# A change to a kernel

A Trainium2 kernel in raw Bass. Each change is traced through the code before it is run; then its result is given, and at the end why.

## The inputs

From the reference program:

~~~python
kernel_name = 'mk_cond_resid_d1_seqx_r4_ac04f9'
~~~

The reference program's inputs, by name, type and shape:

~~~text
x: float32 [32, 64, 1024]
cond_512: float32 [32, 128]
L0_cond_weights: float32 [4, 64, 64, 3]
L0_cond_biases: float32 [4, 64]
L0_cond_mod_w: float32 [4, 64, 128]
L0_cond_mod_b: float32 [4, 64]
~~~

## The kernel

This version passes the check below. Parts that the changes do not touch are left out, as marked.

~~~python
from contextlib import ExitStack
import concourse.bass as bass
from concourse import mybir
F32 = mybir.dt.float32
F32R = mybir.dt.float32r
ACT = mybir.ActivationFunctionType
ALU = mybir.AluOpType
AX_X = mybir.AxisListType.X
P = 128
PASSES = ((0, 0), (0, 1), (1, 0))
V_S0, V_A0, V_B0, V_E1, V_E2, V_D3, V_C, V_SB1, V_SB2, NVEC = range(10)
def modulated_conv_kernel(nc, x, cond, weights, biases, mod_w, mod_b, out):
    B, C, L = x.shape
    LAYERS, _, _, K = weights.shape
    STYLE = cond.shape[1]
    PAIRS = B // 2
    HALF = L // 2
    SCALE2 = 1.0 / (C * K * K)
    SCALE = float(SCALE2 ** 0.5)
    EPS = 1e-8
    BP = B + 2
    XW = L + 12
    NXS = HALF + 6
    NJ = (HALF + 4) // 2
    NM = HALF - 2
    NR, NA, NH = 5, 4, 7
    EDGE = 3
    ctx = ExitStack()
    with ctx:
        def sb(name, shape, dt=F32):
            return ctx.enter_context(nc.sbuf_tensor(name, shape, dt))
        def ps(name, shape):
            return ctx.enter_context(nc.psum_tensor(name, shape, F32))
        def sem(name):
            return ctx.enter_context(nc.semaphore(name))
        def per_slot(make, name, *a):
            return [make(f"{name}{s}", *a) for s in range(2)]
        ident = sb("ident", [P, P])
        wn = sb("wn", [C, LAYERS, C, K])
# ... lines 40 to 46 left out
        style = sb("style", [P, LAYERS, B])
        style2 = sb("style2", [P, LAYERS, B])
        wsq = sb("wsq", [C, LAYERS, C, K])
        wsum = sb("wsum", [C, LAYERS, C])
        wsumT = sb("wsumT", [C, LAYERS, 2, C])
        dt_ = sb("dt_", [P, LAYERS, B])
        dq = sb("dq", [P, LAYERS, B])
        dr = sb("dr", [P, LAYERS, B])
        da = sb("da", [P, LAYERS, B])
        dm = sb("dm", [P, LAYERS, B])
        vec = sb("vec", [P, NVEC, BP])
        blur = sb("blur", [C, 2, 8, C])
        F_st = sb("F_st", [P, 3, C])
        V_st = sb("V_st", [P, 2, P])
        V_hl = sb("V_hl", [P, 2, 2, P], F32R)
        G_mv = sb("G_mv", [P, NA, C])
        w0T = sb("w0T", [P, K, C])
        w0_st = sb("w0_st", [P, 2, P])
        sqrt_warm = sb("sqrt_warm", [P, 1])
        w0_hl = sb("w0_hl", [P, 2, 2, P], F32R)
        y_st = sb("y_st", [C, 6, C])
        z_st = sb("z_st", [P, 3, P])
        o_st = sb("o_st", [P, 3, C])
        xe = sb("xe", [C, 2, B, 8])
        xse = sb("xse", [C, 2, B, 8])
        x0e = sb("x0e", [C, 2, B, 7])
        ye = sb("ye", [P, 2, B, 6])
        ze = sb("ze", [P, 2, B, 5])
        yc = sb("yc", [P, B])
        zc = sb("zc", [P, B])
        oe = sb("oe", [C, B, 2, EDGE])
# ... lines 78 to 87 left out
        p_l0 = per_slot(ps, "p_l0", [P, 2, 512])
        p_out = per_slot(ps, "p_out", [P, 512])
        p_R = ps("p_R", [P, 512])
        p_H = ps("p_H", [P, 512])
        zeroed = sem("zeroed")
        ident_made = sem("ident_made")
        w_loaded = sem("w_loaded")
        mw_loaded = sem("mw_loaded")
        cond_loaded = sem("cond_loaded")
        b_loaded = sem("b_loaded")
        e_loaded = sem("e_loaded")
        x_loaded = [per_slot(sem, f"x_loaded{par}_") for par in range(2)]
        put = {n: sem(f"put_{n}") for n in ("styleT", "w02T", "wsumT", "style", "demod", "GT", "FT",
                                            "x0e", "ye", "ze", "oe", "zc", "oc")}
        copied = {n: sem(f"copied_{n}") for n in ("styleT", "w0_st", "w0h", "G_mv", "F_st", "rest")}
        made = {n: sem(f"made_{n}") for n in ("wsum", "wsumT", "style2", "blur", "dt", "s0", "vec", "V", "w0l", "y_st",
                                              "zc", "xse", "x0e", "ye", "ze", "yc", "c", "oe")}
        dve_step = sem("dve_step")
        act_step = sem("act_step")
        sqrt_done = sem("sqrt_done")
# ... lines 108 to 117 left out
        R_evac = per_slot(sem, "R_evac")
# ... lines 119 to 126 left out
        def wait(eng, s, value):
            if not isinstance(value, int) or value > 0:
                eng.wait_ge(s, value)
        def col(v, n, lo=0, hi=P):
            return vec[lo:hi, v, bass.ds(n, 1)]
        block = ctx.enter_context(nc.Block())
        @block.gpsimd
        def _(pool):
            pool.dma_start(cn[:], cond).then_inc(cond_loaded, 16)
            pool.dma_start(bn[:, 0, :], mod_b).then_inc(b_loaded, 16)
            pool.dma_start(bn[:, 1, :], biases).then_inc(b_loaded, 16)
            for par in range(2):
                for s in range(2):
                    pool.memset(xin[par][s][:, 0:2], 0.0).then_inc(zeroed, 1)
                    pool.memset(xin[par][s][:, L:XW], 0.0).then_inc(zeroed, 1)
            pool.memset(ident[:], 0.0).then_inc(zeroed, 1)
            pool.wait_ge(zeroed, 9)
            pool.affine_select(out=ident[:], in_=ident[:], compare_op=ALU.not_equal, fill=1.0, base=0,
                               pattern=[[-1, P]], channel_multiplier=1).then_inc(ident_made, 1)
            for t in (w0_st, V_st, vec, blur, xe, z_st, x0e, ye, ze):
                pool.memset(t[:], 0.0).then_inc(zeroed, 1)
            count = 18
            for s in range(2):
                for rows, block in ((slice(0, C), NH), (slice(C, P), 0)):
                    pool.wait_ge(zeroed, count)
                    pool.memset(H_st[s][rows, :, block, :].bitcast(F32), 0.0).then_inc(zeroed, 1)
                    count += 1
            pool.wait_ge(zeroed, count)
            pool.wait_ge(made["oe"], 1)
            def put_edges(p):
                for s in range(2):
                    wait(pool, stored[s], 16 * p)
                    n = p * 2 + s
                    pool.tensor_copy(ot[s][:, 0:EDGE], oe[:, bass.ds(n, 1), 0, :].rearrange("c a n -> c (a n)"))\
                        .then_inc(edge_put[s], 1)
                    pool.tensor_copy(ot[s][:, L - EDGE:L], oe[:, bass.ds(n, 1), 1, :].rearrange("c a n -> c (a n)"))\
                        .then_inc(edge_put[s], 1)
# ... lines 164 to 167 left out
        def _(sp):
            sp.dma_start(mwn[:], mod_w.rearrange("(t l) c s -> (l c) t s", t=2)).then_inc(mw_loaded, 16)
            sp.dma_start(wn[:], weights.rearrange("l o i k -> o l i k")).then_inc(w_loaded, 16)
            def load(s, p, par):
                n = p * 2 + s
                wait(sp, xl_made[s], p - 1)
                wait(sp, xr_made[s], p - 1)
                src = x[bass.ds(n, 1), :, :].rearrange("a c l -> (a c) l")
                sp.dma_start(xin[par][s][0:C, 2:2 + L], src).then_inc(x_loaded[par][s], 16)
                sp.dma_start(xin[par][s][C:P, 1:1 + L], src).then_inc(x_loaded[par][s], 16)
            def place_H(p):
                wait(sp, Hl_made, p + 1)
                wait(sp, main_done[1], p)
                sp.dma_start(H_st[1][0:C, :, 0:NH, :].bitcast(F32), H_hl[C:P].bitcast(F32)).then_inc(H_placed[1], 16)
                sp.dma_start(H_st[1][C:P, :, 1:NH + 1, :].bitcast(F32), H_hl[C:P].bitcast(F32)).then_inc(H_placed[1], 16)
            def store(s, p):
                n = p * 2 + s
                wait(sp, out_made[s], 2 * (p + 1))
                wait(sp, edge_put[s], 2 * (p + 1))
                dst = out[bass.ds(n, 1), :, :].rearrange("a c l -> (a c) l")
                sp.dma_start(dst, ot[s][:]).then_inc(stored[s], 16)
            sp.wait_ge(zeroed, 8)
            load(0, 0, 0)
            load(1, 0, 0)
            load(0, 1, 1)
            load(1, 1, 1)
            sp.wait_ge(zeroed, 14)
            sp.dma_start(xe[:, 0, :, 1:8], x[:, :, 0:7].rearrange("b c n -> c b n")).then_inc(e_loaded, 16)
            sp.dma_start(xe[:, 1, :, 0:7], x[:, :, L - 7:L].rearrange("b c n -> c b n")).then_inc(e_loaded, 16)
            place_H(0)
            def turn(p, par):
                load(0, p + 2, par)
                store(0, p)
                load(1, p + 2, par)
                place_H(p + 1)
                store(1, p)
# ... lines 204 to 214 left out
            for s in range(2):
                sp.wait_ge(stored[s], 16 * PAIRS)
        @block.tensor
        def _(pe):
            pe.wait_ge(ident_made, 1)
            pe.wait_ge(mw_loaded, 16)
            pe.wait_ge(cond_loaded, 16)
            for t in range(2):
                pe.transpose(p_l0[0][:, 0, t * P:(t + 1) * P], mwn[:, t, :], ident[:])
            pe.transpose(p_l0[0][:, 0, 2 * P:2 * P + B], cn[:], ident[0:B, 0:B]).then_inc(put["styleT"], 1)
            pe.wait_ge(b_loaded, 32)
            for j in range(2):
                b0 = LAYERS * B + j * LAYERS
                for h in range(2):
                    pe.matmul(p_l0[0][h * C:(h + 1) * C, 1, b0:b0 + LAYERS], bn[:, j, :], ident[0:LAYERS, 0:LAYERS],
                              start=True, stop=True)
            pe.wait_ge(copied["styleT"], 1)
            for l in range(LAYERS):
                ins = pe.matmul(p_l0[0][:, 1, l * B:(l + 1) * B], mwT[:, l].rearrange("p a c -> p (a c)"), cT[:],
                                start=True, stop=True)
            ins.then_inc(put["style"], 1)
            pe.wait_ge(w_loaded, 16)
            for l in (0, 2):
                for k in range(K):
                    c0 = (l // 2 * K + k) * C
                    for h in range(2):
                        ins = pe.matmul(p_out[0][h * C:(h + 1) * C, c0:c0 + C], wn[:, l, :, k], ident[0:C, 0:C],
                                        start=True, stop=True)
            ins.then_inc(put["w02T"], 1)
            pe.wait_ge(made["wsum"], 1)
            for l in range(LAYERS):
                ins = pe.transpose(p_l0[1][0:C, 0, l * C:(l + 1) * C], wsum[:, l, :], ident[0:C, 0:C])
            ins.then_inc(put["wsumT"], 1)
            pe.wait_ge(made["wsumT"], 1)
            pe.wait_ge(made["style2"], 1)
            for l in range(LAYERS):
                ins = pe.matmul(p_l0[1][:, 1, l * B:(l + 1) * B], wsumT[:, l].rearrange("p a c -> p (a c)"),
                                style2[0:C, l, :], start=True, stop=True)
            ins.then_inc(put["demod"], 1)
            pe.wait_ge(made["blur"], 1)
            for m in range(NA):
                k0 = (NA - 1 - m) * C
                pe.transpose(p_out[1][:, k0:k0 + C], blur[:, 1, 2 * m:2 * m + 2, :].rearrange("p t i -> p (t i)"),
                             ident[0:C, 0:C])
            for m in range(3):
                k0 = (NA + m) * C
                ins = pe.transpose(p_out[1][:, k0:k0 + C],
                                   blur[:, 1, 2 * m + 1:2 * m + 3, :].rearrange("p t i -> p (t i)"),
                                   ident[0:C, 0:C])
            ins.then_inc(put["GT"], 1)
            for m in range(3):
                ins = pe.transpose(p_R[:, m * C:(m + 1) * C],
                                   blur[:, 0, 2 * m + 1:2 * m + 3, :].rearrange("p t i -> p (t i)"),
                                   ident[0:C, 0:C])
            ins.then_inc(put["FT"], 1)
            def compose_R(s, p):
                wait(pe, Al_made[s], p + 1)
                if s == 0:
                    wait(pe, R_evac[1], p)
                else:
                    wait(pe, R_evac[0], p + 1)
                for q, (a, b) in enumerate(PASSES):
                    for st in range(2):
                        ins = pe.matmul(p_R[:, st * C:(st + NA) * C], V_hl[:, a, st, :],
                                        A_sb[s][:, b].rearrange("p a c -> p (a c)"),
                                        start=(q == 0 and st == 0), stop=(q == 2 and st == 1),
                                        skip_group_check=True)
                ins.then_inc(R_done[s], 1)
            def compose_H(p):
                wait(pe, Hl_made, p)
                wait(pe, R_evac[0], p + 1)
                wait(pe, R_evac[1], p + 1)
                for c in range(3):
                    for s in range(2):
                        ins = pe.matmul(p_H[s * C:(s + 1) * C, c * C:(c + NR) * C], F_st[:, c, :],
                                        R_sb[s][:].rearrange("p a c -> p (a c)"), start=(c == 0), stop=(c == 2),
                                        skip_group_check=True)
                ins.then_inc(H_done, 1)
            def layer0(s, p):
                wait(pe, xl_made[s], p + 1)
                wait(pe, x0_evac[s], p)
                for bank in range(2):
                    for q, (a, b) in enumerate(PASSES):
                        for st in range(2):
                            e0 = bank * NJ + st
                            ins = pe.matmul(p_l0[s][:, bank, 0:NJ], w0_hl[:, a, st, :], xs[s][:, b, e0:e0 + NJ],
                                            start=(q == 0 and st == 0), stop=(q == 2 and st == 1))
                ins.then_inc(l0_done[s], 1)
            def main(s, p):
                if s == 0:
                    wait(pe, H_placed[0], 2 * (p + 1))
                else:
                    wait(pe, H_placed[1], 32 * (p + 1))
                wait(pe, x0l_made[s], p + 1)
                wait(pe, out_made[s], 2 * p)
                for q, (a, b) in enumerate(PASSES):
                    for t in range(4):
                        blk = NH - 1 - 2 * t
                        ins = pe.matmul(p_out[s][:, 0:NM],
                                        H_st[s][:, a, blk:blk + 2, :].rearrange("p a c -> p (a c)"),
                                        x0[s][:, b, t:t + NM], start=(q == 0 and t == 0), stop=(q == 2 and t == 3))
                ins.then_inc(main_done[s], 1)
            pe.wait_ge(made["w0l"], 1)
            pe.wait_ge(made["style2"], 1)
            pe.wait_ge(copied["styleT"], 1)
            layer0(0, 0)
            pe.wait_ge(made["dt"], 1)
            layer0(1, 0)
            pe.wait_ge(made["V"], 1)
            pe.wait_ge(copied["F_st"], 1)
            compose_R(0, 0)
            compose_R(1, 0)
            compose_H(0)
            pe.wait_ge(copied["rest"], 1)
            pe.wait_ge(made["yc"], 1)
            for k in range(3):
                ins = pe.matmul(p_out[1][:, 0:B], z_st[:, k, :], yc[:], start=(k == 0), stop=(k == 2))
            ins.then_inc(put["zc"], 1)
            compose_R(0, 1)
            pe.wait_ge(made["zc"], 1)
            for k in range(3):
                ins = pe.matmul(p_out[1][0:C, 0:B], o_st[:, k, :], zc[:], start=(k == 0), stop=(k == 2))
            ins.then_inc(put["oc"], 1)
            layer0(0, 1)
            pe.wait_ge(zeroed, 22)
            p_e = p_l0[1][:, 0]
            def edge_x0():
                pe.wait_ge(made["xse"], 1)
                pe.wait_ge(x0_evac[1], 1)
                for k in range(K):
                    ins = pe.matmul(p_e[0:C, 0:2 * B * 6], w0T[0:C, k, :], xse[:, :, :, k:k + 6],
                                    start=(k == 0), stop=(k == K - 1))
                ins.then_inc(put["x0e"], 1)
            def edge_y():
                pe.wait_ge(made["x0e"], 1)
                for k in range(K):
                    c = 4 - 2 * k
                    ins = pe.matmul(p_e[:, 0:2 * B * 5], y_st[:, c:c + 2, :].rearrange("p a c -> p (a c)"),
                                    x0e[:, :, :, k:k + 5], start=(k == 0), stop=(k == K - 1))
                ins.then_inc(put["ye"], 1)
            def edge_z():
                pe.wait_ge(made["ye"], 1)
                for k in range(3):
                    ins = pe.matmul(p_e[:, 0:2 * B * 4], z_st[:, k, :], ye[:, :, :, k:k + 4],
                                    start=(k == 0), stop=(k == 2))
                ins.then_inc(put["ze"], 1)
            def edge_out():
                pe.wait_ge(made["ze"], 1)
                for k in range(3):
                    ins = pe.matmul(p_e[0:C, 0:2 * B * EDGE], o_st[:, k, :], ze[:, :, :, k:k + EDGE],
                                    start=(k == 0), stop=(k == 2))
                ins.then_inc(put["oe"], 1)
            def turn(p):
                compose_R(0, p + 1)
                main(0, p)
                compose_R(1, p + 1)
                layer0(0, p + 1)
                compose_H(p + 1)
                main(1, p)
                layer0(1, p + 1)
# ... lines 375 to 379 left out
            edge_z()
            pe.wait_ge(made["c"], 1)
            main(1, 0)
            edge_out()
            pe.wait_ge(made["oe"], 1)
            layer0(1, 1)
            with pe.Fori(1, PAIRS - 1) as p:
                turn(p)
            main(0, PAIRS - 1)
            main(1, PAIRS - 1)
        @block.scalar
        def _(act):
            def copy(o, a, signal=act_step):
                act.activation(o, a, ACT.Copy).then_inc(signal, 1)
            act.wait_ge(zeroed, 1)
            act.activation(sqrt_warm[:], xin[0][0][:, 0:1], ACT.Sqrt)
            act.wait_ge(put["styleT"], 1)
            copy(cT[:], p_l0[0][:, 0, 2 * P:2 * P + B])
            for h in range(2):
                copy(mwT[:, :, h, :], p_l0[0][:, 0, 0:2 * P].rearrange("p (l c) -> p l c", c=C),
                     copied["styleT"] if h else act_step)
            act.wait_ge(zeroed, 10)
            act.wait_ge(put["w02T"], 1)
            wT = p_out[0][:, 0:3 * C].rearrange("p (k c) -> p k c", c=C)
            copy(w0_st[0:C, 0, 0:C], wT[0:C, 0])
# ... lines 405 to 408 left out
            copy(w0_st[C:P, 1, C:P], wT[C:P, 2], copied["w0_st"])
            act.wait_ge(copied["w0_st"], 1)
            copy(w0_hl[:, 0], w0_st[:], copied["w0h"])
            def split_x(s, p, par, use):
                wait(act, x_loaded[par][s], 32 * (use + 1))
                wait(act, l0_done[s], p)
                act.activation(xs[s][:, 0, 0:NXS - 1], xin[par][s][:, 0:2 * NXS - 2:2], ACT.Copy,
                               scale=col(V_S0, p * 2 + s)).then_inc(xh_made[s], 1)
            def make_A(s, p):
                wait(act, R_done[s], p)
                act.activation(A_sb[s][:, 0], G_mv[:], ACT.Copy, scale=col(V_E2, p * 2 + s)).then_inc(Ah_made[s], 1)
            def evac_R(s, p):
                wait(act, R_done[s], p + 1)
                wait(act, H_done, p)
                act.activation(R_sb[s][:].rearrange("p a c -> p (a c)"), p_R[:, 0:NR * C], ACT.Copy,
                               scale=col(V_E1, p * 2 + s)).then_inc(R_evac[s], 1)
            def evac_x0(s, p):
                wait(act, l0_done[s], p + 1)
                wait(act, x0l_made[s], p)
                n = p * 2 + s
                act.activation(x0f[s][:], p_l0[s][:, :, 0:NJ], ACT.Identity, scale=col(V_A0, n),
                               bias=col(V_B0, n)).then_inc(x0_evac[s], 1)
            def evac_H(p):
                wait(act, H_done, p + 1)
                wait(act, H_placed[0], 2 * p)
                wait(act, H_placed[1], 32 * p)
                act.activation(H_hl[:, 0], p_H[:, 0:NH * C].rearrange("p (a c) -> p a c", c=C), ACT.Copy)\
                   .then_inc(Hh_made, 1)
            def residual(s, p, par):
                wait(act, out_made[s], 2 * (p - 1))
                act.activation(xr[par][s][:], xin[par][s][0:C, 2:2 + L], ACT.Identity, bias=col(V_C, p * 2 + s, 0, C))\
                   .then_inc(xr_made[s], 1)
            act.wait_ge(made["s0"], 1)
            split_x(0, 0, 0, 0)
            act.wait_ge(made["dt"], 1)
            act.activation(dq[:], dt_[:], ACT.Sqrt).then_inc(sqrt_done, 1)
            split_x(1, 0, 0, 0)
            act.wait_ge(put["GT"], 1)
            act.activation(G_mv[:], p_out[1][:, 0:NA * C].rearrange("p (a c) -> p a c", c=C), ACT.Copy,
                           scale=0.125).then_inc(copied["G_mv"], 1)
            act.wait_ge(put["FT"], 1)
            act.activation(F_st[:], p_R[:, 0:3 * C].rearrange("p (a c) -> p a c", c=C), ACT.Copy,
                           scale=0.25).then_inc(copied["F_st"], 1)
            act.wait_ge(made["vec"], 1)
            act.wait_ge(copied["G_mv"], 1)
            make_A(0, 0)
            make_A(1, 0)
            evac_x0(0, 0)
            evac_R(0, 0)
            make_A(0, 1)
            evac_x0(1, 0)
            evac_R(1, 0)
            make_A(1, 1)
            act.wait_ge(zeroed, 15)
            act.activation(o_st[:], p_out[1][:, NA * C:(NA + 3) * C].rearrange("p (a c) -> p a c", c=C), ACT.Copy,
                           scale=0.125).then_inc(act_step, 1)
            copy(w0T[:], wT)
            w2T = p_out[0][:, 3 * C:6 * C].rearrange("p (k c) -> p k c", c=C)
            copy(z_st[C:P, 0, 0:C], w2T[C:P, 0])
            copy(z_st[0:C, 1, 0:C], w2T[0:C, 1])
            copy(z_st[0:C, 1, C:P], w2T[0:C, 0])
            copy(z_st[C:P, 1, 0:C], w2T[C:P, 2])
            copy(z_st[C:P, 1, C:P], w2T[C:P, 1])
            copy(z_st[0:C, 2, C:P], w2T[0:C, 2], copied["rest"])
            split_x(0, 1, 1, 0)
            evac_H(0)
            evac_R(0, 1)
            make_A(0, 2)
            evac_x0(0, 1)
            split_x(1, 1, 1, 0)
            act.wait_ge(made["c"], 1)
            residual(0, 0, 0)
            residual(1, 0, 0)
# ... lines 482 to 487 left out
            def turn(p, par, use):
                split_x(0, p + 1, 1 - par, use)
                evac_R(0, p + 1)
                make_A(0, p + 2)
                split_x(1, p + 1, 1 - par, use)
                evac_R(1, p + 1)
                make_A(1, p + 2)
                evac_x0(0, p + 1)
                residual(0, p + 1, 1 - par)
                evac_H(p + 1)
                residual(1, p + 1, 1 - par)
                evac_x0(1, p + 1)
# ... lines 500 to 503 left out
        def _(dve):
            n_step = [0]
            def step(ins, name=None):
                if name:
                    ins.then_inc(made[name], 1)
                    last[0] = (made[name], 1)
                else:
                    n_step[0] += 1
                    ins.then_inc(dve_step, 1)
                    last[0] = (dve_step, n_step[0])
            last = [None]
            def then():
                dve.wait_ge(*last[0])
            def tt(o, a, b, op, name=None):
                step(dve.tensor_tensor(o, a, b, op), name)
            def ts(o, a, s1, s2=None, op0=ALU.mult, op1=ALU.bypass, name=None):
                if s2 is None:
                    step(dve.tensor_scalar(o, a, s1, None, op0), name)
                else:
                    step(dve.tensor_scalar(o, a, s1, s2, op0, op1), name)
            def stt(o, a, s1, b, op0, op1, name=None):
                step(dve.scalar_tensor_tensor(out=o, in0=a, scalar=s1, in1=b, op0=op0, op1=op1), name)
            dve.wait_ge(w_loaded, 16)
            tt(wsq[:], wn[:], wn[:], ALU.mult)
            then()
            step(dve.tensor_reduce(wsum[:], wsq[:], AX_X, ALU.add), "wsum")
            dve.wait_ge(put["style"], 1)
            dve.wait_ge(zeroed, 12)
            ts(biases2[:].rearrange("p j l -> p (j l)"), p_l0[0][:, 1, LAYERS * B:LAYERS * (B + 2)], 1.0)
            then()
# ... lines 534 to 537 left out
            tt(style2[:], style[:], style[:], ALU.mult, "style2")
            dve.wait_ge(put["wsumT"], 1)
            for h in range(2):
                ts(wsumT[:, :, h, :], p_l0[1][0:C, 0, 0:LAYERS * C].rearrange("p (l c) -> p l c", c=C), 1.0,
                   name="wsumT" if h else None)
            dve.wait_ge(zeroed, 13)
            w = [wn[:, 1:4:2, :, k] for k in range(K)]
            u = [blur[:, :, c + 1, :] for c in range(6)]
            stt(u[1], w[0], 3.0, w[1], ALU.mult, ALU.add)
            stt(u[4], w[2], 3.0, w[1], ALU.mult, ALU.add)
            ts(u[0], w[0], 1.0)
            ts(u[5], w[2], 1.0)
            then()
            stt(u[2], w[1], 2.0, u[1], ALU.mult, ALU.add)
            stt(u[3], w[1], 2.0, u[4], ALU.mult, ALU.add)
            then()
            tt(u[2], u[2], w[2], ALU.add)
            tt(u[3], u[3], w[0], ALU.add, "blur")
            dve.wait_ge(put["demod"], 1)
            ts(dt_[:], p_l0[1][:, 1, 0:LAYERS * B].rearrange("p (l b) -> p l b", b=B), SCALE2, EPS,
               ALU.mult, ALU.add, "dt")
            def make_A(s, p):
                wait(dve, Ah_made[s], p + 1)
                dve.scalar_tensor_tensor(out=A_sb[s][:, 1], in0=G_mv[:], scalar=col(V_E2, p * 2 + s),
                                         in1=A_sb[s][:, 0].bitcast(F32), op0=ALU.mult, op1=ALU.subtract)\
                    .then_inc(Al_made[s], 1)
            def split_x(s, p, par):
                wait(dve, xh_made[s], p + 1)
                dve.scalar_tensor_tensor(out=xs[s][:, 1, 0:NXS - 1], in0=xin[par][s][:, 0:2 * NXS - 2:2],
                                         scalar=col(V_S0, p * 2 + s), in1=xs[s][:, 0, 0:NXS - 1].bitcast(F32),
                                         op0=ALU.mult, op1=ALU.subtract).then_inc(xl_made[s], 1)
            def split_x0(s, p):
                wait(dve, x0_evac[s], p + 1)
                wait(dve, main_done[s], p)
                src = x0f[s][:].rearrange("p a j -> p (a j)")
                dve.tensor_copy(x0[s][:, 0, :], src).then_inc(x0h_made[s], 1)
                dve.wait_ge(x0h_made[s], p + 1)
                dve.tensor_tensor(x0[s][:, 1, :], src, x0[s][:, 0, :].bitcast(F32), ALU.subtract)\
                    .then_inc(x0l_made[s], 1)
            def evac_H(p):
                wait(dve, Hh_made, p + 1)
                dve.tensor_tensor(H_hl[:, 1], p_H[:, 0:NH * C].rearrange("p (a c) -> p a c", c=C),
                                  H_hl[:, 0].bitcast(F32), ALU.subtract).then_inc(Hl_made, 1)
                dve.wait_ge(Hl_made, p + 1)
                wait(dve, main_done[0], p)
                for h in range(2):
                    dve.tensor_copy(H_st[0][h * C:(h + 1) * C, :, h:h + NH, :], H_hl[0:C].bitcast(F32))\
                       .then_inc(H_placed[0], 1)
            def finish(s, p, par):
# ... lines 587 to 591 left out
                for h, (m0, c0) in enumerate(((1, EDGE + 1), (0, EDGE))):
                    cols = slice(c0, c0 + 2 * k - 1, 2)
                    dve.scalar_tensor_tensor(out=ot[s][:, cols], in0=p_out[s][h * C:(h + 1) * C, m0:m0 + k],
                                             scalar=col(V_D3, n, h * C, (h + 1) * C), in1=xr[par][s][:, cols],
                                             op0=ALU.mult, op1=ALU.add).then_inc(out_made[s], 1)
            dve.wait_ge(copied["w0h"], 1)
            tt(w0_hl[:, 1], w0_st[:], w0_hl[:, 0].bitcast(F32), ALU.subtract, "w0l")
            split_x(0, 0, 0)
            dve.wait_ge(sqrt_done, 1)
            step(dve.reciprocal(dr[:], dq[:]))
            then()
            tt(da[:], dr[:], dr[:], ALU.mult)
# ... lines 604 to 611 left out
            tt(vec[:, V_E1, 0:B], style[:, 2, :], style[:, 1, :], ALU.mult)
            tt(vec[:, V_A0, 0:B], dm[:, 1, :], dm[:, 0, :], ALU.mult)
            ts(vec[:, V_B0, 0:B], dm[:, 1, :], bias[:, 0:1], name="vec")
            split_x(1, 0, 0)
            V = [wn[:, 2, :, K - 1 - b] for b in range(K)]
            ts(V_st[0:C, 0, 0:C], V[0], 1.0)
            ts(V_st[C:P, 0, 0:C], V[1], 1.0)
            ts(V_st[C:P, 0, C:P], V[0], 1.0)
            ts(V_st[0:C, 1, 0:C], V[2], 1.0)
            ts(V_st[0:C, 1, C:P], V[1], 1.0)
            ts(V_st[C:P, 1, C:P], V[2], 1.0)
            then()
            ts(V_hl[:, 0], V_st[:], 1.0)
            then()
            tt(V_hl[:, 1], V_st[:], V_hl[:, 0].bitcast(F32), ALU.subtract, "V")
            make_A(0, 0)
            make_A(1, 0)
            ts(vec[:, V_D3, 0:B], dm[:, 3, :], 1.0)
            ts(vec[:, V_SB1, 0:B], style[:, 2, :], bias[:, 1:2])
            ts(vec[:, V_SB2, 0:B], style[:, 3, :], bias[:, 2:3])
            then()
            ts(yc[:], vec[:, V_SB1, 0:B], 2.0, name="yc")
            ts(y_st[:], blur[:, 0, 1:7, :], 0.25, name="y_st")
            split_x0(0, 0)
            make_A(0, 1)
            split_x0(1, 0)
            make_A(1, 1)
            def bc(v, rows, width):
                return vec[rows, v, 0:B].unsqueeze(2).to_broadcast([rows.stop - rows.start, B, width])
            lo, all_ = slice(0, C), slice(0, P)
            evac_H(0)
            dve.wait_ge(put["zc"], 1)
            tt(zc[:], p_out[1][:, 0:B], vec[:, V_E2, 0:B], ALU.mult)
            then()
            tt(zc[:], zc[:], vec[:, V_SB2, 0:B], ALU.add, "zc")
            split_x(0, 1, 1)
            dve.wait_ge(put["oc"], 1)
            tt(vec[0:C, V_C, 0:B], p_out[1][0:C, 0:B], vec[0:C, V_D3, 0:B], ALU.mult)
            then()
            ts(vec[0:C, V_C, 0:B], vec[0:C, V_C, 0:B], bias[0:C, 3:4], op0=ALU.add, name="c")
            dve.wait_ge(zeroed, 18)
            dve.wait_ge(e_loaded, 32)
            for side in range(2):
                tt(xse[:, side], xe[:, side], bc(V_S0, lo, 8), ALU.mult, "xse" if side else None)
            def edge(dst, src, rows, width, scale, offset, name, times=1.0):
                d = [dst[:, side, :, 1 - side:1 - side + width] for side in range(2)]
                for side in range(2):
                    a = src[rows, side * B * width:(side + 1) * B * width].rearrange("p (b n) -> p b n", n=width)
                    tt(d[side], a, bc(scale, rows, width), ALU.mult)
                then()
                for side in range(2):
                    stt(d[side], bc(offset, rows, width), times, d[side], ALU.mult, ALU.add,
                        name if side and name else None)
            p_e = p_l0[1][:, 0]
            def edge_x0():
                dve.wait_ge(put["x0e"], 1)
                edge(x0e, p_e, lo, 6, V_A0, V_B0, "x0e")
            def edge_y():
                dve.wait_ge(put["ye"], 1)
                edge(ye, p_e, all_, 5, V_E1, V_SB1, None, 2.0)
                then()
                stt(ye[0:C, 0, :, 1], vec[0:C, V_SB1, 0:B], -0.25, ye[0:C, 0, :, 1], ALU.mult, ALU.add)
                stt(ye[C:P, 1, :, 4], vec[C:P, V_SB1, 0:B], -0.25, ye[C:P, 1, :, 4], ALU.mult, ALU.add, "ye")
            def edge_z():
                dve.wait_ge(put["ze"], 1)
                edge(ze, p_e, all_, 4, V_E2, V_SB2, "ze")
            def edge_out():
                dve.wait_ge(put["oe"], 1)
                for op in range(3):
                    for side in range(2):
                        d = oe[:, :, side, :]
                        if op == 0:
                            a = p_e[0:C, side * B * EDGE:(side + 1) * B * EDGE]
                            tt(d, a.rearrange("p (b n) -> p b n", n=EDGE), bc(V_D3, lo, EDGE), ALU.mult)
                        elif op == 1:
                            ts(d, d, bias[0:C, 3:4], op0=ALU.add)
                        else:
                            first = 4 if side else 1
                            tt(d, d, xe[:, side, :, first:first + EDGE], ALU.add, "oe" if side else None)
                    if op < 2:
                        then()
            def turn(p, par):
                split_x(0, p + 1, 1 - par)
                make_A(0, p + 2)
                split_x(1, p + 1, 1 - par)
                finish(0, p, par)
                make_A(1, p + 2)
                split_x0(0, p + 1)
                evac_H(p + 1)
                finish(1, p, par)
                split_x0(1, p + 1)
# ... lines 703 to 719 left out
_INS = ["x", "cond_512", "L0_cond_weights", "L0_cond_biases", "L0_cond_mod_w", "L0_cond_mod_b"]
def kernel(**inputs):
# ... lines 722 to 727 left out
    for name in _INS:
        a = _np.ascontiguousarray(inputs[name])
        arrays[f"in_{name}_dram"] = a
        args.append(nc.dram_tensor(f"in_{name}_dram", a.shape, _mybir.dt.from_np(a.dtype), kind="ExternalInput").ap())
    shape = inputs["x"].shape
    args.append(nc.dram_tensor("out_0_dram", shape, _mybir.dt.float32, kind="ExternalOutput").ap())
# ... lines 734 to 737 left out
~~~

## The check

Each version is built for the chip and then run in the instruction-level simulator with its race detector on. The run must end, and the outputs must be finite and agree with the reference within bounds. A version can fail by a data race, a semaphore race, a deadlock, NaN or inf, wrong values, a read of memory that it has not written, or a refusal by the build. The simulator fills memory that was never written with NaN and refuses most reads of bytes that still belong to an earlier tile.

## Change 1, to the kernel above

~~~diff
--- before.py
+++ after.py
@@ -8,6 +8,7 @@
 AX_X = mybir.AxisListType.X
 P = 128
 PASSES = ((0, 0), (0, 1), (1, 0))
+BLURRED = ((1, 0, 0), (3, 1, 0), (3, 3, 1), (1, 3, 3), (0, 1, 3), (0, 0, 1))
 V_S0, V_A0, V_B0, V_E1, V_E2, V_D3, V_C, V_SB1, V_SB2, NVEC = range(10)
 def modulated_conv_kernel(nc, x, cond, weights, biases, mod_w, mod_b, out):
     B, C, L = x.shape
@@ -55,7 +56,7 @@
         da = sb("da", [P, LAYERS, B])
         dm = sb("dm", [P, LAYERS, B])
         vec = sb("vec", [P, NVEC, BP])
-        blur = sb("blur", [C, 2, 8, C])
+        eye3 = sb("eye3", [C, 2, C])
         F_st = sb("F_st", [P, 3, C])
         V_st = sb("V_st", [P, 2, P])
         V_hl = sb("V_hl", [P, 2, 2, P], F32R)
@@ -64,6 +65,7 @@
         w0_st = sb("w0_st", [P, 2, P])
         sqrt_warm = sb("sqrt_warm", [P, 1])
         w0_hl = sb("w0_hl", [P, 2, 2, P], F32R)
+        u_st = sb("u_st", [C, 6, C])
         y_st = sb("y_st", [C, 6, C])
         z_st = sb("z_st", [P, 3, P])
         o_st = sb("o_st", [P, 3, C])
@@ -97,11 +99,12 @@
         b_loaded = sem("b_loaded")
         e_loaded = sem("e_loaded")
         x_loaded = [per_slot(sem, f"x_loaded{par}_") for par in range(2)]
-        put = {n: sem(f"put_{n}") for n in ("styleT", "w02T", "wsumT", "style", "demod", "GT", "FT",
+        put = {n: sem(f"put_{n}") for n in ("styleT", "w02T", "wsumT", "style", "demod", "GT", "FT", "oT",
                                             "x0e", "ye", "ze", "oe", "zc", "oc")}
-        copied = {n: sem(f"copied_{n}") for n in ("styleT", "w0_st", "w0h", "G_mv", "F_st", "rest")}
-        made = {n: sem(f"made_{n}") for n in ("wsum", "wsumT", "style2", "blur", "dt", "s0", "vec", "V", "w0l", "y_st",
-                                              "zc", "xse", "x0e", "ye", "ze", "yc", "c", "oe")}
+        copied = {n: sem(f"copied_{n}") for n in ("styleT", "w0_st", "w0h", "G_mv", "F_st", "Vh", "w02T", "o_st")}
+        made = {n: sem(f"made_{n}") for n in ("wsum", "wsumT", "style2", "dt", "s0", "vec", "V", "w0l", "y_st",
+                                              "zc", "xse", "x0e", "ye", "ze", "yc", "c", "oe_read", "oe")}
+        pool_step = sem("pool_step")
         dve_step = sem("dve_step")
         act_step = sem("act_step")
         sqrt_done = sem("sqrt_done")
@@ -140,11 +143,23 @@
                     pool.memset(xin[par][s][:, 0:2], 0.0).then_inc(zeroed, 1)
                     pool.memset(xin[par][s][:, L:XW], 0.0).then_inc(zeroed, 1)
             pool.memset(ident[:], 0.0).then_inc(zeroed, 1)
-            pool.wait_ge(zeroed, 9)
+            pool.memset(eye3[:], 0.0).then_inc(zeroed, 1)
+            pool.wait_ge(zeroed, 10)
             pool.affine_select(out=ident[:], in_=ident[:], compare_op=ALU.not_equal, fill=1.0, base=0,
                                pattern=[[-1, P]], channel_multiplier=1).then_inc(ident_made, 1)
-            for t in (w0_st, V_st, vec, blur, xe, z_st, x0e, ye, ze):
+            pool.affine_select(out=eye3[:, 1], in_=eye3[:, 1], compare_op=ALU.not_equal, fill=3.0, base=0,
+                               pattern=[[-1, C]], channel_multiplier=1).then_inc(ident_made, 1)
+            for t in (w0_st, vec, V_st, z_st, xe, x0e, ye, ze):
                 pool.memset(t[:], 0.0).then_inc(zeroed, 1)
+            pool.wait_ge(w_loaded, 16)
+            pool.wait_ge(zeroed, 18)
+            V = [wn[:, 2, :, K - 1 - b] for b in range(K)]
+            for rows, places in ((0, ((0, 0, 0), (1, 0, 2), (1, C, 1))), (C, ((0, 0, 1), (0, C, 0), (1, C, 2)))):
+                if rows:
+                    pool.wait_ge(pool_step, 3)
+                for st, cols, k in places:
+                    pool.tensor_copy(V_st[rows:rows + C, st, cols:cols + C], V[k]).then_inc(pool_step, 1)
+            pool.wait_ge(pool_step, 6)
             count = 18
             for s in range(2):
                 for rows, block in ((slice(0, C), NH), (slice(C, P), 0)):
@@ -152,6 +167,12 @@
                     pool.memset(H_st[s][rows, :, block, :].bitcast(F32), 0.0).then_inc(zeroed, 1)
                     count += 1
             pool.wait_ge(zeroed, count)
+            pool.wait_ge(made["s0"], 1)
+            pool.wait_ge(e_loaded, 32)
+            for side in range(2):
+                pool.tensor_tensor(xse[:, side], xe[:, side],
+                                   vec[0:C, V_S0, 0:B].unsqueeze(2).to_broadcast([C, B, 8]), ALU.mult)\
+                    .then_inc(made["xse"], 1)
             pool.wait_ge(made["oe"], 1)
             def put_edges(p):
                 for s in range(2):
@@ -191,7 +212,7 @@
             load(1, 0, 0)
             load(0, 1, 1)
             load(1, 1, 1)
-            sp.wait_ge(zeroed, 14)
+            sp.wait_ge(zeroed, 15)
             sp.dma_start(xe[:, 0, :, 1:8], x[:, :, 0:7].rearrange("b c n -> c b n")).then_inc(e_loaded, 16)
             sp.dma_start(xe[:, 1, :, 0:7], x[:, :, L - 7:L].rearrange("b c n -> c b n")).then_inc(e_loaded, 16)
             place_H(0)
@@ -216,7 +237,7 @@
                 sp.wait_ge(stored[s], 16 * PAIRS)
         @block.tensor
         def _(pe):
-            pe.wait_ge(ident_made, 1)
+            pe.wait_ge(ident_made, 2)
             pe.wait_ge(mw_loaded, 16)
             pe.wait_ge(cond_loaded, 16)
             for t in range(2):
@@ -245,28 +266,28 @@
             for l in range(LAYERS):
                 ins = pe.transpose(p_l0[1][0:C, 0, l * C:(l + 1) * C], wsum[:, l, :], ident[0:C, 0:C])
             ins.then_inc(put["wsumT"], 1)
+            eye = {0: eye3[:, 0], 1: ident[0:C, 0:C], 3: eye3[:, 1]}
+            def blurred(bank, layer, blocks):
+                for block, c0 in blocks:
+                    for j in range(K):
+                        for h in range(2):
+                            if 0 <= c0 + h < 6:
+                                terms = [(k, v) for k, v in enumerate(BLURRED[c0 + h]) if v]
+                            else:
+                                terms = [(0, 0)]
+                            if j < len(terms):
+                                k, v = terms[j]
+                                ins = pe.matmul(bank[h * C:(h + 1) * C, block * C:(block + 1) * C], wn[:, layer, :, k],
+                                                eye[v], start=(j == 0), stop=(j == len(terms) - 1),
+                                                skip_group_check=True)
+                return ins
+            blurred(p_out[1], 3, [(NA - 1 - m, 2 * m - 1) for m in range(NA)]).then_inc(put["GT"], 1)
             pe.wait_ge(made["wsumT"], 1)
             pe.wait_ge(made["style2"], 1)
             for l in range(LAYERS):
                 ins = pe.matmul(p_l0[1][:, 1, l * B:(l + 1) * B], wsumT[:, l].rearrange("p a c -> p (a c)"),
                                 style2[0:C, l, :], start=True, stop=True)
             ins.then_inc(put["demod"], 1)
-            pe.wait_ge(made["blur"], 1)
-            for m in range(NA):
-                k0 = (NA - 1 - m) * C
-                pe.transpose(p_out[1][:, k0:k0 + C], blur[:, 1, 2 * m:2 * m + 2, :].rearrange("p t i -> p (t i)"),
-                             ident[0:C, 0:C])
-            for m in range(3):
-                k0 = (NA + m) * C
-                ins = pe.transpose(p_out[1][:, k0:k0 + C],
-                                   blur[:, 1, 2 * m + 1:2 * m + 3, :].rearrange("p t i -> p (t i)"),
-                                   ident[0:C, 0:C])
-            ins.then_inc(put["GT"], 1)
-            for m in range(3):
-                ins = pe.transpose(p_R[:, m * C:(m + 1) * C],
-                                   blur[:, 0, 2 * m + 1:2 * m + 3, :].rearrange("p t i -> p (t i)"),
-                                   ident[0:C, 0:C])
-            ins.then_inc(put["FT"], 1)
             def compose_R(s, p):
                 wait(pe, Al_made[s], p + 1)
                 if s == 0:
@@ -321,17 +342,21 @@
             pe.wait_ge(made["dt"], 1)
             layer0(1, 0)
             pe.wait_ge(made["V"], 1)
-            pe.wait_ge(copied["F_st"], 1)
             compose_R(0, 0)
+            blurred(p_H, 1, [(m, 2 * m) for m in range(3)]).then_inc(put["FT"], 1)
             compose_R(1, 0)
-            compose_H(0)
-            pe.wait_ge(copied["rest"], 1)
+            blurred(p_out[1], 3, [(NA + m, 2 * m) for m in range(3)]).then_inc(put["oT"], 1)
+            pe.wait_ge(copied["w02T"], 1)
             pe.wait_ge(made["yc"], 1)
             for k in range(3):
-                ins = pe.matmul(p_out[1][:, 0:B], z_st[:, k, :], yc[:], start=(k == 0), stop=(k == 2))
+                ins = pe.matmul(p_out[0][:, 0:B], z_st[:, k, :], yc[:], start=(k == 0), stop=(k == 2))
             ins.then_inc(put["zc"], 1)
+            pe.wait_ge(copied["F_st"], 1)
+            compose_H(0)
             compose_R(0, 1)
             pe.wait_ge(made["zc"], 1)
+            pe.wait_ge(copied["G_mv"], 1)
+            pe.wait_ge(copied["o_st"], 1)
             for k in range(3):
                 ins = pe.matmul(p_out[1][0:C, 0:B], o_st[:, k, :], zc[:], start=(k == 0), stop=(k == 2))
             ins.then_inc(put["oc"], 1)
@@ -339,7 +364,7 @@
             pe.wait_ge(zeroed, 22)
             p_e = p_l0[1][:, 0]
             def edge_x0():
-                pe.wait_ge(made["xse"], 1)
+                pe.wait_ge(made["xse"], 2)
                 pe.wait_ge(x0_evac[1], 1)
                 for k in range(K):
                     ins = pe.matmul(p_e[0:C, 0:2 * B * 6], w0T[0:C, k, :], xse[:, :, :, k:k + 6],
@@ -347,6 +372,7 @@
                 ins.then_inc(put["x0e"], 1)
             def edge_y():
                 pe.wait_ge(made["x0e"], 1)
+                pe.wait_ge(made["y_st"], 1)
                 for k in range(K):
                     c = 4 - 2 * k
                     ins = pe.matmul(p_e[:, 0:2 * B * 5], y_st[:, c:c + 2, :].rearrange("p a c -> p (a c)"),
@@ -354,14 +380,15 @@
                 ins.then_inc(put["ye"], 1)
             def edge_z():
                 pe.wait_ge(made["ye"], 1)
+                pe.wait_ge(R_evac[1], 2)
                 for k in range(3):
-                    ins = pe.matmul(p_e[:, 0:2 * B * 4], z_st[:, k, :], ye[:, :, :, k:k + 4],
+                    ins = pe.matmul(p_R[:, 0:2 * B * 4], z_st[:, k, :], ye[:, :, :, k:k + 4],
                                     start=(k == 0), stop=(k == 2))
                 ins.then_inc(put["ze"], 1)
             def edge_out():
                 pe.wait_ge(made["ze"], 1)
                 for k in range(3):
-                    ins = pe.matmul(p_e[0:C, 0:2 * B * EDGE], o_st[:, k, :], ze[:, :, :, k:k + EDGE],
+                    ins = pe.matmul(p_R[0:C, 0:2 * B * EDGE], o_st[:, k, :], ze[:, :, :, k:k + EDGE],
                                     start=(k == 0), stop=(k == 2))
                 ins.then_inc(put["oe"], 1)
             def turn(p):
@@ -381,8 +408,8 @@
             pe.wait_ge(made["c"], 1)
             main(1, 0)
             edge_out()
-            pe.wait_ge(made["oe"], 1)
             layer0(1, 1)
+            pe.wait_ge(made["oe_read"], 1)
             with pe.Fori(1, PAIRS - 1) as p:
                 turn(p)
             main(0, PAIRS - 1)
@@ -440,15 +467,23 @@
                    .then_inc(xr_made[s], 1)
             act.wait_ge(made["s0"], 1)
             split_x(0, 0, 0, 0)
-            act.wait_ge(made["dt"], 1)
-            act.activation(dq[:], dt_[:], ACT.Sqrt).then_inc(sqrt_done, 1)
             split_x(1, 0, 0, 0)
             act.wait_ge(put["GT"], 1)
             act.activation(G_mv[:], p_out[1][:, 0:NA * C].rearrange("p (a c) -> p a c", c=C), ACT.Copy,
                            scale=0.125).then_inc(copied["G_mv"], 1)
-            act.wait_ge(put["FT"], 1)
-            act.activation(F_st[:], p_R[:, 0:3 * C].rearrange("p (a c) -> p a c", c=C), ACT.Copy,
-                           scale=0.25).then_inc(copied["F_st"], 1)
+            act.wait_ge(made["dt"], 1)
+            act.activation(dq[:], dt_[:], ACT.Sqrt).then_inc(sqrt_done, 1)
+            act.wait_ge(pool_step, 6)
+            copy(V_hl[:, 0], V_st[:], copied["Vh"])
+            act.wait_ge(zeroed, 14)
+            copy(w0T[:], wT)
+            w2T = p_out[0][:, 3 * C:6 * C].rearrange("p (k c) -> p k c", c=C)
+            copy(z_st[C:P, 0, 0:C], w2T[C:P, 0])
+            copy(z_st[0:C, 1, 0:C], w2T[0:C, 1])
+            copy(z_st[0:C, 1, C:P], w2T[0:C, 0])
+            copy(z_st[C:P, 1, 0:C], w2T[C:P, 2])
+            copy(z_st[C:P, 1, C:P], w2T[C:P, 1])
+            copy(z_st[0:C, 2, C:P], w2T[0:C, 2], copied["w02T"])
             act.wait_ge(made["vec"], 1)
             act.wait_ge(copied["G_mv"], 1)
             make_A(0, 0)
@@ -456,20 +491,15 @@
             evac_x0(0, 0)
             evac_R(0, 0)
             make_A(0, 1)
+            act.wait_ge(put["FT"], 1)
+            act.activation(F_st[:], p_H[:, 0:3 * C].rearrange("p (a c) -> p a c", c=C), ACT.Copy,
+                           scale=0.25).then_inc(copied["F_st"], 1)
+            evac_R(1, 0)
             evac_x0(1, 0)
-            evac_R(1, 0)
             make_A(1, 1)
-            act.wait_ge(zeroed, 15)
+            act.wait_ge(put["oT"], 1)
             act.activation(o_st[:], p_out[1][:, NA * C:(NA + 3) * C].rearrange("p (a c) -> p a c", c=C), ACT.Copy,
-                           scale=0.125).then_inc(act_step, 1)
-            copy(w0T[:], wT)
-            w2T = p_out[0][:, 3 * C:6 * C].rearrange("p (k c) -> p k c", c=C)
-            copy(z_st[C:P, 0, 0:C], w2T[C:P, 0])
-            copy(z_st[0:C, 1, 0:C], w2T[0:C, 1])
-            copy(z_st[0:C, 1, C:P], w2T[0:C, 0])
-            copy(z_st[C:P, 1, 0:C], w2T[C:P, 2])
-            copy(z_st[C:P, 1, C:P], w2T[C:P, 1])
-            copy(z_st[0:C, 2, C:P], w2T[0:C, 2], copied["rest"])
+                           scale=0.125).then_inc(copied["o_st"], 1)
             split_x(0, 1, 1, 0)
             evac_H(0)
             evac_R(0, 1)
@@ -540,22 +570,6 @@
             for h in range(2):
                 ts(wsumT[:, :, h, :], p_l0[1][0:C, 0, 0:LAYERS * C].rearrange("p (l c) -> p l c", c=C), 1.0,
                    name="wsumT" if h else None)
-            dve.wait_ge(zeroed, 13)
-            w = [wn[:, 1:4:2, :, k] for k in range(K)]
-            u = [blur[:, :, c + 1, :] for c in range(6)]
-            stt(u[1], w[0], 3.0, w[1], ALU.mult, ALU.add)
-            stt(u[4], w[2], 3.0, w[1], ALU.mult, ALU.add)
-            ts(u[0], w[0], 1.0)
-            ts(u[5], w[2], 1.0)
-            then()
-            stt(u[2], w[1], 2.0, u[1], ALU.mult, ALU.add)
-            stt(u[3], w[1], 2.0, u[4], ALU.mult, ALU.add)
-            then()
-            tt(u[2], u[2], w[2], ALU.add)
-            tt(u[3], u[3], w[0], ALU.add, "blur")
-            dve.wait_ge(put["demod"], 1)
-            ts(dt_[:], p_l0[1][:, 1, 0:LAYERS * B].rearrange("p (l b) -> p l b", b=B), SCALE2, EPS,
-               ALU.mult, ALU.add, "dt")
             def make_A(s, p):
                 wait(dve, Ah_made[s], p + 1)
                 dve.scalar_tensor_tensor(out=A_sb[s][:, 1], in0=G_mv[:], scalar=col(V_E2, p * 2 + s),
@@ -597,6 +611,10 @@
             dve.wait_ge(copied["w0h"], 1)
             tt(w0_hl[:, 1], w0_st[:], w0_hl[:, 0].bitcast(F32), ALU.subtract, "w0l")
             split_x(0, 0, 0)
+            split_x(1, 0, 0)
+            dve.wait_ge(put["demod"], 1)
+            ts(dt_[:], p_l0[1][:, 1, 0:LAYERS * B].rearrange("p (l b) -> p l b", b=B), SCALE2, EPS,
+               ALU.mult, ALU.add, "dt")
             dve.wait_ge(sqrt_done, 1)
             step(dve.reciprocal(dr[:], dq[:]))
             then()
@@ -612,17 +630,7 @@
             tt(vec[:, V_E1, 0:B], style[:, 2, :], style[:, 1, :], ALU.mult)
             tt(vec[:, V_A0, 0:B], dm[:, 1, :], dm[:, 0, :], ALU.mult)
             ts(vec[:, V_B0, 0:B], dm[:, 1, :], bias[:, 0:1], name="vec")
-            split_x(1, 0, 0)
-            V = [wn[:, 2, :, K - 1 - b] for b in range(K)]
-            ts(V_st[0:C, 0, 0:C], V[0], 1.0)
-            ts(V_st[C:P, 0, 0:C], V[1], 1.0)
-            ts(V_st[C:P, 0, C:P], V[0], 1.0)
-            ts(V_st[0:C, 1, 0:C], V[2], 1.0)
-            ts(V_st[0:C, 1, C:P], V[1], 1.0)
-            ts(V_st[C:P, 1, C:P], V[2], 1.0)
-            then()
-            ts(V_hl[:, 0], V_st[:], 1.0)
-            then()
+            dve.wait_ge(copied["Vh"], 1)
             tt(V_hl[:, 1], V_st[:], V_hl[:, 0].bitcast(F32), ALU.subtract, "V")
             make_A(0, 0)
             make_A(1, 0)
@@ -631,7 +639,6 @@
             ts(vec[:, V_SB2, 0:B], style[:, 3, :], bias[:, 2:3])
             then()
             ts(yc[:], vec[:, V_SB1, 0:B], 2.0, name="yc")
-            ts(y_st[:], blur[:, 0, 1:7, :], 0.25, name="y_st")
             split_x0(0, 0)
             make_A(0, 1)
             split_x0(1, 0)
@@ -639,20 +646,31 @@
             def bc(v, rows, width):
                 return vec[rows, v, 0:B].unsqueeze(2).to_broadcast([rows.stop - rows.start, B, width])
             lo, all_ = slice(0, C), slice(0, P)
+            split_x(0, 1, 1)
+            dve.wait_ge(put["zc"], 1)
+            tt(zc[:], p_out[0][:, 0:B], vec[:, V_E2, 0:B], ALU.mult)
+            then()
+            tt(zc[:], zc[:], vec[:, V_SB2, 0:B], ALU.add, "zc")
+            w = [wn[:, 1, :, k] for k in range(K)]
+            u = [u_st[:, c, :] for c in range(6)]
+            stt(u[1], w[0], 3.0, w[1], ALU.mult, ALU.add)
+            stt(u[4], w[2], 3.0, w[1], ALU.mult, ALU.add)
+            ts(u[0], w[0], 1.0)
+            ts(u[5], w[2], 1.0)
+            then()
+            stt(u[2], w[1], 2.0, u[1], ALU.mult, ALU.add)
+            stt(u[3], w[1], 2.0, u[4], ALU.mult, ALU.add)
+            then()
+            tt(u[2], u[2], w[2], ALU.add)
+            tt(u[3], u[3], w[0], ALU.add)
+            then()
+            ts(y_st[:], u_st[:], 0.25, name="y_st")
             evac_H(0)
-            dve.wait_ge(put["zc"], 1)
-            tt(zc[:], p_out[1][:, 0:B], vec[:, V_E2, 0:B], ALU.mult)
-            then()
-            tt(zc[:], zc[:], vec[:, V_SB2, 0:B], ALU.add, "zc")
-            split_x(0, 1, 1)
             dve.wait_ge(put["oc"], 1)
             tt(vec[0:C, V_C, 0:B], p_out[1][0:C, 0:B], vec[0:C, V_D3, 0:B], ALU.mult)
             then()
             ts(vec[0:C, V_C, 0:B], vec[0:C, V_C, 0:B], bias[0:C, 3:4], op0=ALU.add, name="c")
             dve.wait_ge(zeroed, 18)
-            dve.wait_ge(e_loaded, 32)
-            for side in range(2):
-                tt(xse[:, side], xe[:, side], bc(V_S0, lo, 8), ALU.mult, "xse" if side else None)
             def edge(dst, src, rows, width, scale, offset, name, times=1.0):
                 d = [dst[:, side, :, 1 - side:1 - side + width] for side in range(2)]
                 for side in range(2):
@@ -674,15 +692,16 @@
                 stt(ye[C:P, 1, :, 4], vec[C:P, V_SB1, 0:B], -0.25, ye[C:P, 1, :, 4], ALU.mult, ALU.add, "ye")
             def edge_z():
                 dve.wait_ge(put["ze"], 1)
-                edge(ze, p_e, all_, 4, V_E2, V_SB2, "ze")
+                edge(ze, p_R, all_, 4, V_E2, V_SB2, "ze")
             def edge_out():
                 dve.wait_ge(put["oe"], 1)
                 for op in range(3):
                     for side in range(2):
                         d = oe[:, :, side, :]
                         if op == 0:
-                            a = p_e[0:C, side * B * EDGE:(side + 1) * B * EDGE]
-                            tt(d, a.rearrange("p (b n) -> p b n", n=EDGE), bc(V_D3, lo, EDGE), ALU.mult)
+                            a = p_R[0:C, side * B * EDGE:(side + 1) * B * EDGE]
+                            tt(d, a.rearrange("p (b n) -> p b n", n=EDGE), bc(V_D3, lo, EDGE), ALU.mult,
+                               "oe_read" if side else None)
                         elif op == 1:
                             ts(d, d, bias[0:C, 3:4], op0=ALU.add)
                         else:
~~~

### Trace

**Step 1. Hunks in order.**
- New table BLURRED. SBUF: blur removed; eye3 and u_st added.
- Semaphores: put["oT"]; copied Vh, w02T and o_st replace rest; made loses blur and gains oe_read; pool_step is new.
- Pool: eye3 memset inserted, wait 10 instead of 9, second affine_select, new memset order, V_st copies, xse products.
- SP: xe wait on zeroed goes from 14 to 15.
- PE: ident_made 2; `blurred` into p_out[1], p_H and p_out[1]; zc product in p_out[0]; compose_H later; edge_z and edge_out in p_R; new waits.
- ACT: sqrt later, V_hl high half, w0T/z_st copies earlier, F_st from p_H, o_st alone.
- DVE: blur block becomes u_st, later; dt, split_x(1), V, xse, evac_H and the edge reads move.

**Step 2. BLURRED.** The removed code gave u[0]=w0, u[1]=3w0+w1, u[2]=3w0+3w1+w2, u[3]=w0+3w1+3w2, u[4]=w1+3w2, u[5]=w2. The six rows match. GT's first block, m=0, c0=-1: h=0 is outside 0..5, so the term is `(0, 0)` times `eye3[:, 0]`, which is zeros. That equals the zeroed blur column 0. At m=3, c0=5: h=0 is u[5] and h=1 is zeros. The oT and FT blocks use c0=2m, matching blur 2m+1. The values agree.

**Step 3. Do the groups in one bank clear each other?** For a block, j runs outside h, and the halves are different quadrants (C=64). The next block in the same quadrants starts after both halves have ended their terms. The PSUM page of the Trainium skill says that `first_mm` clears bits, not data, over bank × written quadrants, so finished groups keep their sums. No loss arises.

**Step 4. Zeroed counts after the insertion.** Pool increments: eight xin memsets give 1..8, ident 9, eye3 10. Then `pool.wait_ge(zeroed, 10)` and the two selects. Then w0_st 11, vec 12, V_st 13, z_st 14, xe 15, x0e 16, ye 17, ze 18. The old order was ident 9, w0_st 10, V_st 11, vec 12, blur 13, xe 14, z_st 15. Each waiter is checked against the new list:
- SP, 8 for xin: first eight, holds.
- SP, 15 for xe: holds.
- DVE, 12, for vec: vec is 12, holds.
- ACT, 14 before z_st copies: z_st is 14, holds.
- PE, 22: 18 plus four H_st memsets, holds.
- ACT, `act.wait_ge(zeroed, 10)` before `copy(w0_st[0:C, 0, 0:C], wT[0:C, 0])`: no hunk alters it. w0_st is now 11, so this wait is met by the xin, ident and eye3 memsets alone.

**Step 5. Does another edge order the w0_st memset before ACT's copies?** ACT also waits for `put["w02T"]`. Before that increment PE waits for ident_made 2, mw_loaded, cond_loaded, b_loaded 32, copied["styleT"] and w_loaded. The ident_made increments come from the two selects, issued ahead of `pool.memset(t[:], 0.0)` for w0_st, so they cannot report it. The DMA semaphores come from SP transfers and from Pool transfers issued at the start. copied["styleT"] is ACT's own, after put["styleT"], which rests on the same selects. ACT's earlier wait is zeroed 1. Nothing carries increment 11 to ACT.

The memset covers all of w0_st, while ACT writes quarters of it from partition 0 up. Both are writes to the same SBUF bytes on two engines. ACT's next zeroed wait is 14, after the copies and after the w0_hl copy. Lines 405 to 408 are unseen, but the first w0_st copy is printed directly before them, so no wait there could protect it. The two writes are unordered.

**Step 6. What would the memset do in practice?** Pool probably runs it soon after the selects, long before the weights are loaded and transposed, so the values would usually survive. That is timing, not an edge. The race detector looks for the edge.

**Step 7. V_st on Pool.** Memset is 13, and `pool.wait_ge(zeroed, 18)` plus w_loaded stand before the copies. The first three use rows 0..63, and the second three wait for pool_step 3. Sources are wn rows 0..63; the destinations at 64..127 belong to other cores, but wn was written by a DMA that has been waited for. ACT waits for pool_step 6 before `copy(V_hl[:, 0], V_st[:], copied["Vh"])`, and DVE waits Vh. This is ordered.

**Step 8. xse on Pool.** It reads xe after e_loaded 32 and V_S0 after made["s0"]. Operands are SBUF only, legal for Pool. Each side increments once, and PE asks for 2. Closed by `pe.wait_ge(made["xse"], 2)`.

**Step 9. Shared PSUM banks.** GT goes to p_out[1] before any other use. oT returns there after compose_R(0,0), whose Al_made follows Ah_made, which ACT issues after waiting copied["G_mv"]; the read of the bank has finished. The oc product waits for copied["o_st"]. The zc product overwrites p_out[0] after copied["w02T"], ACT's last read of it; DVE's read is ended by made["zc"] before PE goes on to oc and main(0, 0). p_H holds FT until `pe.wait_ge(copied["F_st"], 1)`, ahead of compose_H(0). In p_R, edge_z waits R_evac[1] 2, edge_out waits made["ze"], and oe_read stands before the loop's compose_R. The exact place of compose_R(1, 1) is in lines 375 to 379, left out, and is not guessed.

**Step 10. Can the new waits lock?** ACT does split_x(1,0), then GT, then made["dt"]. GT needs only loaded weights and ident. DVE does split_x(0), split_x(1), then demod; demod needs wsumT and style2, both earlier. PE's layer0(1,0) comes after made["dt"]. FT follows compose_R(0,0), and ACT meets put["FT"] after evac_R(0,0), which needs only R_done[0]. oT follows compose_R(1,0), whose A came before. DVE's put["zc"] needs yc and w02T, both earlier. No cycle in the printed lines.

**Step 11. y_st.** u_st is written and fenced by `then()` between dependent stages; made["y_st"] is now waited for in edge_y. This replaces the lost blur path.

**Step 12. Weighing.** Arithmetic, bank reuse and progress hold as far as printed. One fault stands: eye3's memset shifted the count, and ACT's threshold of 10 no longer includes the w0_st memset, while other thresholds were kept in step. The missing edge exists on every schedule and is met early in the prologue. The expected outcome is a report of a data race between Pool's memset and ACT's copy on w0_st.

Verdict before the run: it fails with a data race (chance of passing: 4 in 100).

### Result

The version failed with a data race.

~~~text
RaceCondition: Single-core race (core 0)
WRITE(w0_st) without proper synchronization with prior op WRITE(w0_st) which is Pool instruction #21, but this WRITE is only synchronized with Pool instructions through #20.
Prior Instruction I-72 :  PL Memset out=[dt.float32@w0_st_set:[[256, 128], [1, 256]]] mode=Const constant=0  update:S[zeroed]++1
Current Instruction I-712 : ACT Activation wait:S[put_w02T]>=1 out=[dt.float32@w0_st_set:[[256, 64], [1, 64]]] in=[dt.float32@p_out0_set:[[512, 64], [1, 64]], 0, 1, 0] func=ActivationFunctionType.Copy  update:S[act_step]++1
~~~

## Trying a fix

Step 4 and step 5 found this fault: Pool instruction #21 is the `w0_st` memset, increment 11, while `act.wait_ge(zeroed, 10)` covers Pool only through #20. ACT has to wait for 11; the other printed `zeroed` thresholds already match the new order.

~~~diff
--- before.py
+++ after.py
@@ -426,5 +426,5 @@
                 copy(mwT[:, :, h, :], p_l0[0][:, 0, 0:2 * P].rearrange("p (l c) -> p l c", c=C),
                      copied["styleT"] if h else act_step)
-            act.wait_ge(zeroed, 10)
+            act.wait_ge(zeroed, 11)
             act.wait_ge(put["w02T"], 1)
             wT = p_out[0][:, 0:3 * C].rearrange("p (k c) -> p k c", c=C)
~~~

Waiting for 11 puts ACT's `w0_st` copies after Pool's memset. It cannot lock: Pool issues that memset before its waits on `w_loaded` and `pool_step`. No count or space total changes. The remaining risk is a second fault behind the first, in the moved PSUM groups, the Pool copies, or the left-out lines around the edge products; the printed orders there appear closed, so a pass is likely. Chance of passing: 87 in 100.

The patched version passed the check.

The pass confirms that ACT's `w0_st` copies are now ordered after Pool's memset, and that no second fault shows in the simulator; the patched version was not run on a chip. The patch cures the fault and adds no more order than needed. It keeps the whole change and gives up only the chance of starting those copies before the memset ends. The try above credits `act.wait_ge(zeroed, 10)` with too much: by itself that wait reaches only the `eye3` memset. The order through #20, the second select just before the `w0_st` memset, comes from `ident_made` by way of `put["styleT"]`.

## Why change 1 failed

The rule comes from the message and the code: two writes by different engines to the same bytes need a semaphore edge. The page "Trainium Architecture — The Big Picture" of the Trainium skill says that engines synchronize only through semaphores and that unsynced concurrent access to the same memory is a real hazard. A chip could therefore lose weights copied before a late memset. Before the change there was no `eye3`, `w0_st` was increment 10, and the same wait covered it.

The trace in hindsight. The forecast was right. Steps 4 and 5 decided it, and their counts of `zeroed` hold. Step 5's "quarters of it" is wrong: the message shows 64 partitions by 64 of 256 elements, which is one eighth of `w0_st`; the overlap with the memset is the same. Step 4's list omits `dve.wait_ge(zeroed, 18)`, which the new order also meets, since `ze` is 18.

Step 7 is false in one place: "the destinations at 64..127 belong to other cores". Q7 cores are counted from the operand's start partition, so copies starting at 64 use the first four cores, the same ones that serve rows 0..63. The verdict does not rest on this: the waits for `zeroed` 18 and `pool_step` 3 stand anyway.

Step 10's "GT needs only loaded weights and ident" holds for the operands alone, once `eye3` is added. PE reaches those matmuls only after `copied["styleT"]` and `made["wsum"]`, which ACT and DVE give earlier in their streams, so no lock follows.

The pass of the patched version settles, for the simulator, the doubts on bank reuse, the new waits and `compose_R(1, 1)`, whose place lies in left-out lines.

To carry over. When an increment is inserted into, removed from or moved within a counted semaphore sequence, renumber every producer and check each waiter's threshold against it, including waits that no hunk touches.
